# A change to a kernel

A Trainium2 kernel in Tile. Each change is traced through the code before it is run; then its result is given, and at the end why.

## The inputs

From the reference program:

~~~python
kernel_name = 'mk_conv_preact_d2_conv_nchw384_25aa02'
def setup_inputs(seed: int = 0):
    np.random.seed(seed)
    _w = jnp.asarray
    def _rec_inputs():
        import jax
        import jax.numpy as jnp
        _gk = jax.random.key(seed)
        x = -0.0001538 + 1 * jax.random.normal(jax.random.fold_in(_gk, 1), (4, 384, 64, 64), jnp.float32)
        return x
    x = _rec_inputs()
    def _L0_conv_setup():
        import jax, jax.numpy as jnp
        import numpy as np
        DIM = 384
        D_STATE = 16
        D_CONV = 4
        EXPAND = 2
        D_INNER = EXPAND * DIM
        DT_RANK = DIM // 16
        B_SZ, H_SP, W_SP = (4, 64, 64)
        def _silu(v):
            return v * jax.nn.sigmoid(v)
        key = jax.random.key(seed)
        ks = jax.random.split(key, 12)
        s = lambda k, shape, scale: jax.random.normal(k, shape, dtype=jnp.float32) * scale
        x = jax.random.normal(ks[0], (B_SZ, DIM, H_SP, W_SP), dtype=jnp.float32)
        inputs = {'x': x, 'ln_w': jnp.ones((DIM,), jnp.float32), 'ln_b': jnp.zeros((DIM,), jnp.float32), 'in_proj_w': s(ks[1], (2 * D_INNER, DIM), DIM ** (-0.5)), 'conv_w': s(ks[2], (D_INNER, 1, D_CONV), D_CONV ** (-0.5)), 'conv_b': s(ks[3], (D_INNER,), 0.02), 'x_proj_w': s(ks[4], (DT_RANK + 2 * D_STATE, D_INNER), D_INNER ** (-0.5)), 'dt_w': s(ks[5], (D_INNER, DT_RANK), DT_RANK ** (-0.5)), 'dt_b': s(ks[6], (D_INNER,), 0.5) - 4.0, 'A_log': jnp.log(jnp.broadcast_to(jnp.arange(1, D_STATE + 1, dtype=jnp.float32), (D_INNER, D_STATE))), 'D': jnp.ones((D_INNER,), jnp.float32), 'out_proj_w': s(ks[7], (DIM, D_INNER), D_INNER ** (-0.5))}
        return inputs
    _L0_conv_all = _L0_conv_setup()
    _L0_conv_in = {k: v for k, v in _L0_conv_all.items() if k in ('ln_w', 'ln_b', 'in_proj_w', 'conv_w', 'conv_b', 'x_proj_w', 'dt_w', 'dt_b', 'A_log', 'D', 'out_proj_w', )}
    del _L0_conv_all
    def _L1_conv_setup():
        import jax, jax.numpy as jnp
        import numpy as np
        K, P, S, HEADS = (3, 1, 2, 12)
        key = jax.random.key(seed)
        ks = jax.random.split(key, 6)
        B, C, H, W = (8, 384, 64, 64)
        k4h = K ** 4 * HEADS
        return {'x': jax.random.normal(ks[0], (B, C, H, W), jnp.float32), 'attn_w': jax.random.normal(ks[1], (k4h, C), jnp.float32) * 0.02, 'attn_b': jnp.zeros((k4h,), jnp.float32), 'conv_w': jax.random.normal(ks[2], (K * K * C, C), jnp.float32) * np.sqrt(2.0 / (K * K * C)), 'proj_w': jax.random.normal(ks[3], (C, C), jnp.float32) * 0.02, 'proj_b': jnp.zeros((C,), jnp.float32)}
    _L1_conv_all = _L1_conv_setup()
    _L1_conv_in = {k: v for k, v in _L1_conv_all.items() if k in ('attn_w', 'attn_b', 'conv_w', 'proj_w', 'proj_b', )}
    del _L1_conv_all
    return {
        "x": x,
        "L0_conv_ln_w": _L0_conv_in["ln_w"],
        "L0_conv_ln_b": _L0_conv_in["ln_b"],
        "L0_conv_in_proj_w": _L0_conv_in["in_proj_w"],
        "L0_conv_conv_w": _L0_conv_in["conv_w"],
        "L0_conv_conv_b": _L0_conv_in["conv_b"],
        "L0_conv_x_proj_w": _L0_conv_in["x_proj_w"],
        "L0_conv_dt_w": _L0_conv_in["dt_w"],
        "L0_conv_dt_b": _L0_conv_in["dt_b"],
        "L0_conv_A_log": _L0_conv_in["A_log"],
        "L0_conv_D": _L0_conv_in["D"],
        "L0_conv_out_proj_w": _L0_conv_in["out_proj_w"],
        "L1_conv_attn_w": _L1_conv_in["attn_w"],
        "L1_conv_attn_b": _L1_conv_in["attn_b"],
        "L1_conv_conv_w": _L1_conv_in["conv_w"],
        "L1_conv_proj_w": _L1_conv_in["proj_w"],
        "L1_conv_proj_b": _L1_conv_in["proj_b"],
    }
~~~

## The kernel

This version passes the check below. Parts that the changes do not touch are left out, as marked.

~~~python
from contextlib import ExitStack
import concourse.bass as bass
import concourse.tile as tile
from concourse import mybir
from concourse._compat import with_exitstack
F32 = mybir.dt.float32
AF = mybir.ActivationFunctionType
ALU = mybir.AluOpType
AX = mybir.AxisListType
P = 128
C = 384
NCB = C // P
DI = 768
NJ = DI // P
NS = 16
RK = 24
KC = 4
TM = 241
CG = 32
NQ = DI // CG
NG = NS // 4
HEADS = 12
HD = C // HEADS
KK = 9
GW = 11
NR = 4
ROWS = 2 * NR + 1
EXP_LN = "natural_log_exp_and_others"
class InOrder:
# ... lines 30 to 33 left out
        self.last = None
        self.before = []
# ... lines 36 to 45 left out
    def behind(self, later, ins):
        self.tc.add_manual_dep(later, ins.name, self.NEXT, reason="program order")
    def apart(self, calls):
        first = self.last
# ... lines 50 to 57 left out
        self.before = group[:-1]
# ... lines 59 to 63 left out
    for cb in range(n):
        ve.bn_aggr(mv[:, cb, :], st[cb])
    yield False
    ps = psum.tile([P, 2, TM], F32, tag="mm", name="pm")
    for cb in range(n):
# ... lines 69 to 73 left out
    ps = psum.tile([P, 2, TM], F32, tag="mm", name="pv")
    for cb in range(n):
        pe.matmul(ps[:, 0, 0:1], blk, mv[:, cb, 1:2], start=(cb == 0), stop=False)
    for cb in range(n):
# ... lines 78 to 84 left out
def mamba_layer(ctx, tc, x, w, x1, sc1, bi1, bi4, consts, early, behind):
    nc = tc.nc
    B, _, L = x.shape
    blk4, ident, eps, one = consts
    W = early.W
    pe, ve, ae, gp, sp = (
        InOrder(tc, e) for e in (nc.tensor, nc.vector, nc.scalar, nc.gpsimd, nc.sync)
    )
    wp = ctx.enter_context(tc.tile_pool(name="wp", bufs=1))
    small = ctx.enter_context(tc.tile_pool(name="small", bufs=2))
    io = ctx.enter_context(tc.tile_pool(name="io", bufs=1))
# ... lines 96 to 98 left out
    front = fronts.enter_context(tc.tile_pool(name="front", bufs=1, side="right"))
    cross = ctx.enter_context(tc.tile_pool(name="cross", bufs=2))
    rep = ctx.enter_context(tc.tile_pool(name="rep", bufs=3))
    scan = ctx.enter_context(tc.tile_pool(name="scan", bufs=6))
    back = fronts.enter_context(tc.tile_pool(name="back", bufs=2, side="right"))
    xo = back.tile([P, NCB, 2 * ROWS - 1, W + 1], F32, tag="xo", name="xo", bufs=1)
    dram = ctx.enter_context(tc.tile_pool(name="dscr", bufs=3, space=bass.MemoryType.DRAM))
    pmm = ctx.enter_context(tc.tile_pool(name="pmm", bufs=2, space=bass.MemoryType.PSUM))
    pbb = ctx.enter_context(tc.tile_pool(name="pbb", bufs=1, space=bass.MemoryType.PSUM))
    pda = ctx.enter_context(tc.tile_pool(name="pda", bufs=1, space=bass.MemoryType.PSUM))
    py = ctx.enter_context(tc.tile_pool(name="py", bufs=1, space=bass.MemoryType.PSUM))
    def load(name, shape, pool=wp):
        t = pool.tile(shape, F32, tag=name, name=name)
        sp.dma_start(t, w[name])
        return t
    mhalf = wp.tile([P, 1], F32, tag="mhalf", name="mhalf")
    gp.memset(mhalf, -0.5)
    XT = 242
# ... lines 117 to 121 left out
        n, cb = divmod(i, NCB)
# ... lines 123 to 131 left out
        n, cb = divmod(i, NCB)
        ve.bn_stats(xstats[b][:, cb, n, :], xs)
    norms = []
    def x_coeffs(b):
# ... lines 136 to 140 left out
        def parts():
# ... lines 142 to 144 left out
            pb = pmm.tile([P, 2, TM], F32, tag="mm", name="pb")
# ... lines 146 to 193 left out
        for cb in range(NCB):
# ... lines 195 to 198 left out
    chunks = [(b, ci, t0, min(TM, L - t0)) for b in range(B) for ci, t0 in enumerate(range(0, L, TM))]
    NC = -(-L // TM)
    NU = NQ // 2
# ... lines 202 to 205 left out
    live = {}
# ... lines 207 to 216 left out
        c.ps = pmm.tile([P, 2, TM], F32, tag="mm", name="ps_ln")
        for cb in range(NCB):
# ... lines 219 to 230 left out
    def f_square(c, room=None):
        t, u = c.t, c.u
        if room is None and c is live.get(2):
            room = xo.rearrange("p cb r w -> p cb (r w)")[:, :, 2 * XT :]
        if room is None:
            room = front.tile([P, NJ, KC - 1 + TM], F32, tag="xb", name="sq")
# ... lines 237 to 240 left out
        c.ps = pmm.tile([P, 2, TM], F32, tag="mm", name="ps_var")
        for cb in range(NCB):
# ... lines 243 to 245 left out
        ae.activation(v, v, AF.Ln, bias=eps)
    def f_pow(c):
        v = c.ps[:, 0, : c.t]
        ae.activation(v, v, AF.Exp, scale=-0.5)
# ... lines 250 to 261 left out
        pp = pmm.tile([P, 2, TM], F32, tag="mm", name="ps_in")
# ... lines 263 to 290 left out
    def f_conv(c, jj):
# ... lines 292 to 294 left out
        c.xc.append(cross.tile([P, 2, 1 + TM], F32, tag=f"xc{jj}", name="xc"))
        c.cv = pp = pmm.tile([P, 2, TM], F32, tag="mm", name="ps_cv")
# ... lines 297 to 337 left out
        px = pmm.tile([P, 2, TM], F32, tag="mm", name="ps_xd")
# ... lines 339 to 356 left out
        pp = pmm.tile([P, 2, TM], F32, tag="mm", name="ps_dt")
# ... lines 358 to 391 left out
        c.pl[jj] = pmm.tile([P, 2, TM], F32, tag="mm", name="ps_lg")
# ... lines 393 to 400 left out
    def at(f, *args):
# ... lines 402 to 417 left out
    def v_norm(ch, cb):
        if (i := NEW.get(ch + 1)) is not None:
            c = early.pairs[i][0]
            rows = xo[:, cb, c.lo :, 1 : W + 1]
# ... lines 422 to 430 left out
    def v_fetch(q, cb):
        early.wq[q, cb] = back.tile([P, C], F32, tag="wq", name="wq", bufs=4)
# ... lines 433 to 440 left out
    def v_item(ch, n):
# ... lines 442 to 445 left out
        pv = pmm.tile([P, 2, TM], F32, tag="mm", name="ps_v").rearrange("p a b -> p (a b)")[:, :C]
        for cb in range(NCB):
# ... lines 448 to 455 left out
        early.v = back.tile([P, C], F32, tag="v", name="v", bufs=1)
# ... lines 457 to 466 left out
    plan = {
# ... lines 468 to 490 left out
        (16, LATE): [at(f_dt, 2), at(f_plog, 0)],
        (17, EARLY): [f_spread],
        (17, LATE): [at(f_plog, 1)],
        (18, EARLY): [at(f_dtx, 0)],
        (18, READY): [at(f_plog, 2), at(f_dtx, 1), f_log],
        (19, READY): [at(f_dtx, 2)],
# ... lines 497 to 507 left out
    behinds = {
        (0, SCAN): [at(v_item, 0)],
        (1, READY): [at(v_next, 0)],
        (2, EARLY): [at(v_item, 1)],
        (3, POOL): [at(v_next, 1)],
        (4, SCAN): [at(v_item, 2)],
        (5, POOL): [at(v_next, 2)],
        (5, LATE): [at(v_item, 3)],
        (7, EARLY): [at(v_next, 3)],
        (8, SCAN): [at(v_load, 0)],
        (8, LATE): [at(v_item, 4)],
        (9, POOL): [at(v_load, 1)],
        (9, MID): [at(v_next, 4)],
        (10, READY): [at(v_load, 2)],
        (10, LATE): [at(v_norm, 0)],
        (11, EARLY): [v_begin],
        (11, MID): [at(v_norm, 1), at(v_norm, 2)],
    }
    def chunk(k):
        if k not in live:
            c = live[k] = Chunk()
            c.b, c.ci, c.t0, c.n = chunks[k]
            c.t, c.last = TM, live.get(k - 1)
# ... lines 531 to 539 left out
    def parts(s, when):
# ... lines 541 to 545 left out
        for k in range(s // NU + 3, s // NU - 4, -1):
            if 0 <= k < len(chunks):
                r = s - NU * (k - 2)
# ... lines 549 to 551 left out
                for part in plan.get((r, when), []) + ends.get((r - 3 * NU, when), []):
                    part(chunk(k))
        for part in behinds.get((s % NU, when), []):
            part(s // NU)
    das = [pda.tile([P, 1024], F32, tag=f"da{i}", name=f"da{i}") for i in range(2)]
    for da in das:
# ... lines 558 to 561 left out
    class Unit:
        def __init__(self, n):
            k, m = divmod(n, NU)
# ... lines 565 to 570 left out
            self.first = h == 0
    def unit(n):
        if not 0 <= n < NU * len(chunks):
# ... lines 574 to 577 left out
    def s_fetch(n):
        u, u2 = unit(n), unit(n + 1)
        dxr = rep.tile([P, 2, 496], F32, tag="dxr", name="dxr")[:, :, : 2 * TM]
        for r in range(4):
            sp.dma_start(dxr[CG * r : CG * (r + 1)], u.c.dxd[u.j].rearrange("c (a i) t -> c a (i t)", a=2))
        dxr = dxr.rearrange("p a (i t) -> p a i t", i=2)
        u.dxr, u2.dxr = dxr[:, 0], dxr[:, 1]
    def s_fetch_dt(n):
        u, u2 = unit(n), unit(n + 1)
        u.dtr = u2.dtr = rep.tile([P, 4, TM], F32, tag="dtr", name="dtr", bufs=2)
        for r in range(4):
            sp.dma_start(u.dtr[CG * r : CG * (r + 1)], u.c.dtd[u.j])
    def s_inputs(u):
# ... lines 591 to 597 left out
        gp.tensor_mul(
            u.h4[:, :, ND:, 1:],
            u.dxr[:, :, :t].unsqueeze(2).to_broadcast([P, 2, NG - ND, t]),
            c.bc[0][:, :, :t].unsqueeze(1).to_broadcast([P, 2, NG - ND, t]),
        )
    def s_inputs2(u):
        t = u.t
        ve.tensor_mul(
            u.h4[:, :, :ND, 1:],
            u.dxr[:, :, :t].unsqueeze(2).to_broadcast([P, 2, ND, t]),
            bp[:, :, :t].unsqueeze(1).to_broadcast([P, 2, ND, t]),
        )
    def s_decay(u, k):
        da, seg = das[k], u.seg
        def state(g):
            return lambda: ae.activation(
                da[:, g * seg + 1 : (g + 1) * seg],
                u.dtr[:, u.i0 + k, : u.t],
                AF.Exp,
                scale=aneg[:, u.q0 + k, g : g + 1],
            )
        ae.apart([state(g) for g in range(NG)])
    def s_scan(u, k):
        hk = u.h[:, k * NG * u.seg : (k + 1) * NG * u.seg]
        ve.tensor_tensor_scan(hk, das[k][:, : NG * u.seg], hk, 0.0, ALU.mult, ALU.add)
    def s_carry(u):
        ae.copy(u.h4[:, :, :, 0:1], u.st[:, u.q0 : u.q0 + 2, :].unsqueeze(3))
    def s_save(u):
        ae.copy(u.st[:, u.q0 : u.q0 + 2, :].unsqueeze(3), u.h4[:, :, :, TM:])
    def s_outputs(u):
        gp.tensor_mul(
            u.h4[:, :, :, :TM], u.h4[:, :, :, :TM], u.c.bc[1].unsqueeze(1).to_broadcast([P, 2, NG, TM])
        )
    def s_sum(u, u2):
# ... lines 632 to 635 left out
        for i in range(4):
            own = slice(CG * i, CG * (i + 1))
            pe.matmul(
                y[own, :t], ddiag[:, u.j, own], c.xc[u.j // 2][:, u.j % 2, :TM], start=True, stop=False, skip_group_check=True
# ... lines 640 to 657 left out
    def e_load(c):
        c.lo = 1 if c.ci == 0 else 0
        c.xr = io.tile([P, NCB, XT], F32, tag="xr", name="xr")
        sp.dma_start(c.xr[:, :, c.lo : TM], e_tokens(c, x))
    def e_project(c, cb):
        lo = c.lo
        po = pmm.tile([P, 2, TM], F32, tag="mm", name="ps_out")
        pe.matmul(po[:, 0, lo:], ident, c.xr[:, cb, lo:TM], start=True, stop=False)
# ... lines 666 to 669 left out
        ae.activation(c.xr[:, cb, lo:TM], po[:, 0, lo:], AF.Identity, accum_out=c.sums[:, cb : cb + 1])
    def e_mean(c):
        n = TM - c.lo
        if c.ci == 0:
            st1[c.b] = small.tile([P, NC, 3], F32, tag="st1", name="st1")
            gp.memset(st1[c.b][:, 0:1, 0:1], float(NCB * n))
            gp.memset(st1[c.b][:, 1:, 0:1], float(NCB * TM))
        ae.activation(
# ... lines 678 to 680 left out
            scale=1.0 / (NCB * n),
            accum_out=st1[c.b][:, c.ci, 1:2],
        )
    def e_store(c):
        n = TM - c.lo
        ae.activation(
            c.zs[:, :NCB, :n],
            c.xr[:, :, c.lo : TM],
            AF.Square,
            scale=-1.0,
# ... lines 691 to 693 left out
        sp.dma_start(e_tokens(c, x1), c.xr[:, :, c.lo : TM])
        if c.ci == NC - 1:
            b = c.b
            made = group_norm_coeffs(
                pe, ve, ae, gp, small, pmm, blk4, mhalf, [st1[b].rearrange("p a s -> p (a s)")], sc1[:, b : b + 1], bi1[:, b : b + 1]
            )
            def parts():
                yield from made
                ae.mul(bi4[:, b : b + 1], bi1[:, b : b + 1], 4.0)
            norms.append([parts(), False])
    first, second, third = chunk(0), chunk(1), chunk(2)
    spare = xo.rearrange("p cb r w -> p cb (r w)")
    f_load(first)
    f_load(second)
    sp.dma_start(win[:, :, DI:], w["win"][:, :, DI:])
    ssum = load("ssum", [P, CG])
    dvec = load("dvec", [P, NJ])
    wout = load("wout", [P, NJ, NCB, P])
    x_coeffs(0)
    while norms:
        norm_part(norms[0][1])
    w_taps(0, 2)
    f_mean(first)
    w_bias(0, 2)
    f_center(first)
    f_load(third)
    f_square(first)
    f_var(first)
    w_bias(2, 3)
    f_root(first)
    f_pow(first)
    w_bias(3, NJ)
    f_scale(first)
# ... lines 727 to 729 left out
    f_x(first, 0)
    f_mean(second)
    ve.reduce_sum(cws, cw, AX.X)
# ... lines 733 to 735 left out
    f_x(first, 1)
    f_square(second, spare[:, :, XT:])
    f_conv(first, 0)
# ... lines 739 to 741 left out
    f_x(first, 2)
    f_scale(second)
    f_conv(first, 1)
    f_conv(first, 2)
    f_silu(first)
    w_bias(NJ, 2 * NJ)
    w_scale(1)
    f_bc(first)
    f_xd(first)
    f_spread(first)
    for jj in range(NJ // 2):
        f_dt(first, jj)
    f_b(first)
    for jj in range(NJ // 2):
        f_plog(first, jj)
        f_dtx(first, jj)
    f_log(first)
    ae.activation(aneg, aneg, AF.Exp)
# ... lines 760 to 762 left out
    for jj in range(NJ // 2):
        f_z(first, jj)
    pending = []
    front_end = NU * (len(chunks) - 1) - 1
    for s in range(-4, NU * (len(chunks) + 2)):
        k, m = divmod(s, NU)
# ... lines 769 to 772 left out
        parts(s, EARLY)
        if m % 4 == 3 or s >= NU * len(chunks):
# ... lines 775 to 777 left out
        if (u := unit(s - 3)) is not None and not u.first and u.j % 2:
            s_gate(u)
        parts(s, READY)
        b, ci = chunks[k][:2] if 0 <= k < len(chunks) else (B, 0)
        if b + 1 < B:
            n, e = divmod(NU * ci + m - 3, NU // 2)
            if e == 0 and 0 < n <= NCB * NX:
                x_stat(b + 1, n - 1, pending.pop())
            if e == 1 and 0 <= n < NCB * NX:
                pending.append(x_load(b + 1, n))
            if e == 2 and n == NCB * NX:
                x_coeffs(b + 1)
        for i in range(2):
            if (u := unit(s)) is not None:
                s_scan(u, i)
            if i == 1:
                parts(s, SCAN)
            if (u := unit(s + 1)) is not None:
                if i == 0:
                    s_carry(u)
                s_decay(u, i)
            if i == 0 and (u := unit(s - 1)) is not None:
                s_save(u)
        if (u := unit(s - 1)) is not None:
            s_outputs(u)
        norm_part(True)
        parts(s, POOL)
        if (u := unit(s + 2)) is not None:
            s_inputs(u)
        if (u := unit(s - 2)) is not None and not u.first:
            s_sum(unit(s - 3), u)
        parts(s, MID)
        parts(s, LATE)
# ... lines 811 to 818 stand in the diff
        NT = H // (2 * NR)
        self.i, self.W = i, W
        self.b, self.t = divmod(i, NT)
        self.first, self.last = self.t == 0, self.t == NT - 1
        self.lo = 1 if self.first else 0
        self.vin, self.ain, self.bd = {}, {}, {}
        self.vd = None
    def load(self, sp, x1, xr):
        c, W = self, self.W
        for cb in range(NCB):
            sp.dma_start(
                xr[:, cb, c.lo :, :],
                x1[c.b, :, (2 * NR * c.t + c.lo - 1) * W : (2 * NR * c.t + ROWS - 1) * W].rearrange(
                    "(p cb) (r w) -> p cb r w", cb=NCB, w=W
                )[:, cb],
            )
        self.xr = xr
    def pixels(self, gp, ae, xp, sc1, bi1):
        c, W, b = self, self.W, self.b
        gp.memset(xp[:, 0, :, :, 0:1], 0.0)
        if c.first:
            gp.memset(xp[:, :, :, 0, :], 0.0)
        for kj in range(3):
            j0 = 1 if kj == 0 else 0
            w0 = 2 * j0 + kj - 1
            for odd in range(2):
                r0 = 1 if odd else 2 * c.lo
                i0 = NR + 1 if odd else c.lo
                i1 = ROWS if odd else NR + 1
                ae.activation(
                    xp[:, kj, :, i0:i1, j0:],
                    c.xr[:, :, r0:ROWS:2, w0 : W - 2 + kj : 2],
                    AF.Identity,
                    bias=bi1[:, b : b + 1],
                    scale=sc1[:, b : b + 1],
                )
            yield
        c.xf = xp.rearrange("p kj cb r w -> p kj cb (r w)")
    def pixel(self, q):
        ki, kj = divmod(q, 3)
        row = (0, NR + 1, 1)[ki]
        return self.xf[:, kj, :, row * self.NW : (row + NR) * self.NW]
    def pool(self, ve, t2, t3):
        self.t2 = t2
        ve.tensor_add(t2, self.pixel(4), self.pixel(5))
        ve.tensor_add(t3, self.pixel(7), self.pixel(8))
        ve.tensor_add(t2, t2, t3)
    def pool_rows(self, gp, ae, t2, t3, sc, bi4):
        self.t2 = t2
        b = self.b
        gp.tensor_add(t3, self.xr[:, :, 1 : ROWS - 1 : 2, :], self.xr[:, :, 2:ROWS:2, :])
        cells = t3.rearrange("p cb i (j k) -> p (cb i) j k", k=2)
        gp.tensor_add(t2.rearrange("p cb (i j) -> p (cb i) j", i=NR), cells[:, :, :, 0], cells[:, :, :, 1])
        ae.activation(t2, t2, AF.Identity, bias=bi4[:, b : b + 1], scale=sc[:, b : b + 1])
    def weights(self, pe, ve, ae, sp, psa, pool, wa, ab, ad, gp=None):
        HO = HEADS * KK
        NH = HO * KK // 2
        at = pool.tile([P, 2 * NH], F32, tag="at", name="at")
        def scores(h):
            for cb in range(NCB):
                pe.matmul(
                    psa[:, h, :NH],
                    self.t2[:, cb, :],
                    wa[:, cb, h * NH : (h + 1) * NH],
                    start=(cb == 0),
                    stop=(cb == NCB - 1),
                )
        scores(0)
        if gp is not None:
            yield
        scores(1)
        yield
        ve.scalar_tensor_tensor(
            at.rearrange("p (h a) -> p h a", h=2),
            psa[:, :, :NH],
            0.25,
            ab.rearrange("p (h a) -> p h a", h=2),
            ALU.mult,
            ALU.add,
        )
        qs = at.rearrange("p (q a) -> p q a", q=KK)
        mx = pool.tile([P, HO], F32, tag="mx", name="mx", bufs=1)
        ve.reduce_max(mx, at.rearrange("p (q a) -> p a q", q=KK), AX.X)
        if gp is not None:
            yield
        ve.tensor_sub(qs, qs, mx.unsqueeze(1).to_broadcast([P, KK, HO]))
        if gp is None:
            yield
        ae.activation(at, at, AF.Exp, scale=float(HD) ** -0.5)
        if gp is not None:
            yield
        rs = pool.tile([P, HO], F32, tag="rs", name="rs1", bufs=1)
        ve.reduce_sum(rs, at.rearrange("p (q a) -> p a q", q=KK), AX.X)
        ve.reciprocal(rs, rs)
        if gp is not None:
            yield
        (gp or ve).tensor_mul(qs, qs, rs.unsqueeze(1).to_broadcast([P, KK, HO]))
        if gp is not None:
            yield
        sp.dma_start(ad[: P * KK, :].rearrange("(p q) a -> p (q a)", q=KK), at)
    def values(self, pe, wv, q, ps):
        pix = self.pixel(q)
        for cb in range(NCB):
            pe.matmul(ps, pix[:, cb, :], wv[:, cb, q, :], start=(cb == 0), stop=(cb == NCB - 1))
class Early:
    def __init__(self, tiles, nt, tokens, batches):
        chunks = -(-tokens // TM)
        self.W = tiles[0].W
        self.tiles, self.starts, self.wq, self.pairs = [], [], {}, []
        start = 0
        for c, c2 in zip(tiles[::2], tiles[1::2]):
            start = max(start, chunks * (c.b + 1) + 3)
            if start + 4 > chunks * batches - 1:
                break
            self.tiles += [c, c2]
            self.pairs.append((c, c2))
            self.starts.append(start)
            start += 4
@with_exitstack
def outlook_layer(ctx, tc, x1, w, out, sc1, bi1, bi4, weights, ready, tiles):
    nc = tc.nc
    B, _, H, W = out.shape
    NW = W // 2
    HO = HEADS * KK
    NGW = 3
    VQ = 3
    STEPS = (
        ("load", -14, -2), ("pixels", -11, -1), ("h0", -10, 0), ("h1", -9, 1), ("max", -8, 1),
        ("exp", -7, 1), ("sum", -6, 2), ("mul", -5, 2), ("store", -4, 3),
    )
    START = (
        ("load", -8, -2), ("pixels", -5, -1), ("h0", -4, 0), ("h2", -4, 0), ("max", -4, 0),
        ("exp", -4, 0), ("sum", -3, 1), ("mul", -3, 1), ("store1", -2, 2),
    )
# ... lines 953 to 969 stand in the diff
        c.load(sp, x1, io.tile([P, NCB, ROWS, W], F32, tag="xr", name="xr", bufs=4))
    def p_pixels(c):
        t2 = act.tile([P, NCB, NR * NW], F32, tag="t2", name="t2")
        if c.vd is not None:
            t3 = act.tile([P, VQ, C], F32, tag="vst", name="t3", bufs=3).rearrange("p q c -> p (q c)")
# ... lines 975 to 982 stand in the diff
    def p_weights(c):
        psa = pa.tile([P, 2, 512], F32, tag="psa", name="psa")
        c.made = c.weights(pe, ve, ae, sp, psa, act, wa, ab, ads[c.i % len(ads)], gp if c.vd is not None else None)
        if c.vd is None:
            next(c.made)
            next(c.made)
    def p_values(c, q):
        if c.vd is not None:
            return
        if q % VQ == 0:
            c.vst = act.tile([P, VQ, C], F32, tag="vst", name="vst", bufs=3)
        psv = pv.tile([P, 512], F32, tag="pv", name="psv")
        c.values(pe, wv, q, psv[:, :C])
        ae.copy(c.vst[:, q % VQ, :], psv[:, :C])
        if q % VQ == VQ - 1:
            sp.dma_start(
# ... lines 999 to 1005 stand in the diff
        sp.dma_start(dst[:, :full, :], src[row : row + full * n, :].rearrange("(g p) a -> p g a", p=n))
        if full < NGW:
            sp.dma_start(dst[: src.shape[0] - row - full * n, full, :], src[row + full * n :, :])
        return dst
    def p_fetch_weights(c, r):
        c.ain[r] = fetch(c, r, "ain", HO, ads[c.i % len(ads)])
    def p_fetch_values(c, r):
        c.vin[r] = fetch(c, r, "vin", C, vds[c.i % 2] if c.vd is None else c.vd)
# ... lines 1014 to 1020 stand in the diff
            for g in range(mine):
                gp.tensor_mul(
                    bd[:, g],
                    c.ain[r][:, g : g + 1, :].to_broadcast([n, GW, HO]),
                    own.unsqueeze(2).to_broadcast([n, GW, HO]),
                )
        for k in range(GW * part // parts, GW * (part + 1) // parts):
            ae.mul(bd[:, mine:, k, :], c.ain[r][:, mine:], own[:, k : k + 1])
    def p_attend(c, r):
        c.ps = ps = pt.tile([P, NCB, 512], F32, tag="ps", name="ps")
        for g in range(NGW):
            nw = min(GW, NW - g * GW)
            n = nw * KK
            for hg in range(NCB):
                for i in range(4):
                    k = 4 * hg + i
                    pe.matmul(
                        ps[HD * i : HD * (i + 1), hg, g * GW * KK : g * GW * KK + n],
                        c.vin[r][:n, g, k * HD : (k + 1) * HD],
                        c.bd[r][:n, g, :nw, k * KK : (k + 1) * KK],
                        start=True,
# ... lines 1042 to 1048 stand in the diff
            gp.memset(fold[:, :, 1:, :], 0.0)
            gp.tensor_copy(fold[:, :, 0, :], tiles[c.i - 1].fold[:, :, ROWS - 1, :])
    def p_fold(c, r):
        for hg in range(NCB):
            src = c.ps[:, hg, : NW * KK].rearrange("p (w ki kj) -> p ki w kj", ki=3, kj=3)
            dst = c.fold[:, hg, 2 * r : 2 * r + 3, 0:W].rearrange("p ki (w kj) -> p ki w kj", kj=2)
            ve.tensor_add(dst, dst, src[:, :, :, 0:2])
            dst = c.fold[:, hg, 2 * r : 2 * r + 3, 2 : W + 1 : 2]
            ve.tensor_add(dst, dst, src[:, :, :, 2])
    def p_project(c, r0, r1, size):
        if r0 == c.lo:
            c.ot = io.tile([P, NCB, ROWS, W], F32, tag="ot", name="ot", bufs=1)
        step = size // W
        y0 = 2 * NR * c.t - 1
        for cb in range(NCB):
            for q0 in range(r0, r1, step):
                q1 = min(r1, q0 + step)
                n = (q1 - q0) * W
                pso = pv.tile([P, 512], F32, tag="pv", name="pso")
                for cc in range(NCB):
                    pe.matmul(
                        pso[:, :n],
                        wpr[:, cc, cb, :],
                        c.fold[:, cc, q0:q1, 1 : W + 1],
                        start=(cc == 0),
                        stop=(cc == NCB - 1),
                    )
                ve.scalar_tensor_tensor(
                    c.ot[:, cb, q0:q1, :],
                    pso[:, :n].rearrange("p (r w) -> p r w", w=W),
                    pb[:, cb : cb + 1],
                    c.xr[:, cb, q0:q1, :],
# ... lines 1081 to 1083 left out
                if q1 == r1:
                    stores.append(lambda cb=cb: sp.dma_start(
# ... lines 1086 to 1088 left out
                yield
    def tile_at(i):
        return tiles[i] if 0 <= i < len(tiles) else None
    def ahead(old, mid, r):
        return (old, r) if r < NR else (mid, r - NR)
    when = {}
    def due(t, kind, c):
        when.setdefault((max(t, -NR), kind), []).append(c)
    for c in tiles:
        n = NR * c.i
        if c in ready:
            continue
        if c.vd is None:
            due(n - 8, "load", c)
            due(n - 6, "pixels", c)
            due(n - 4, "weights", c)
        else:
            for kind, t, first in STEPS if c.i > 1 else START:
                due(max(n + t + (2 if kind == "load" and tiles[c.i + 1].vd is None else 0), first + 2 * (c.i - 1)), kind, c)
    def run(t, kind, do):
        for c in when.get((t, kind), []):
            do(c)
    step = lambda c: next(c.made, None)
    projects, stores = iter(()), []
    for i in range(-1, len(tiles)):
        mid, old = tile_at(i + 1), tile_at(i)
# ... lines 1115 to 1121 stand in the diff
            if old and r + 1 < NR:
                p_fetch_values(old, r + 1)
            run(t, "store1", step)
            if r == 0:
                if (done := tile_at(i - 1)) and done is not tiles[-1]:
                    projects = p_project(done, done.lo, ROWS if done.last else 2 * NR, (320 if done.last else 256) if even else 512)
                if old:
                    p_clear(old)
            run(t, "weights", p_weights)
            c, k = ahead(old, mid, r + 2)
            if c:
                p_fetch_weights(c, k)
            if even:
                while stores:
                    stores.pop(0)()
            run(t, "store", step)
            run(t, "load", p_load)
# ... lines 1139 to 1144 stand in the diff
                if c:
                    p_blocks(c, k, n, len(qs))
                if mid and mid not in ready:
                    p_values(mid, q)
            run(t, "weights", step)
            run(t, "h0", p_weights)
            run(t, "h1", step)
            if even:
                next(projects, None)
            else:
                for _ in projects:
                    pass
                while stores:
                    stores.pop(0)()
            if old:
                p_attend(old, r)
                p_fold(old, r)
            if even and r in (0, 1):
                next(projects, None)
            run(t, "h0", step)
            run(t, "h2", step)
            run(t, "pixels", p_pixels)
            run(t, "max", step)
            run(t, "exp", step)
            run(t, "sum", step)
            run(t, "mul", step)
            if old is tiles[-1] and r > 0:
                for _ in p_project(old, (old.lo, 4, 6)[r - 1], (4, 6, ROWS)[r - 1], 512):
# ... lines 1173 to 1233 stand in the diff
    x = w["x"]
    B, _, H, W = x.shape
    dram = ctx.enter_context(tc.tile_pool(name="dram", bufs=1, space=bass.MemoryType.DRAM))
    cp = ctx.enter_context(tc.tile_pool(name="cp", bufs=1))
    x1 = dram.tile([B, C, H * W], F32, tag="x1", name="x1")
    blk4 = cp.tile([P, P], F32, tag="blk4", name="blk4")
    nc.sync.dma_start(blk4, w["blk4"])
    ident = cp.tile([P, P], F32, tag="ident", name="ident")
    nc.sync.dma_start(ident, w["ident"])
    eps = cp.tile([P, 1], F32, tag="eps", name="eps")
    nc.gpsimd.memset(eps, 1e-5)
    one = cp.tile([P, 1], F32, tag="one", name="one")
    nc.gpsimd.memset(one, 1.0)
    sc1 = cp.tile([P, B], F32, tag="sc1", name="sc1")
    bi1 = cp.tile([P, B], F32, tag="bi1", name="bi1")
    consts = (blk4, ident, eps, one)
    bi4 = cp.tile([P, B], F32, tag="bi4", name="bi4")
    weights, ready = {}, []
    NT = H // (2 * NR)
    tiles = [OutlookTile(i, H, W) for i in range(B * NT)]
# ... lines 1254 to 1260 stand in the diff
        except StopIteration:
            pass
        started.append(True)
    started = []
    mamba_layer(tc, x.rearrange("b c h w -> b c (h w)"), w, x1, sc1, bi1, bi4, consts, early, behind)
    outlook_layer(tc, x1, w, out, sc1, bi1, bi4, weights, ready, tiles)
def layouts(inputs):
    import numpy as np
    g = {k: np.asarray(v) for k, v in inputs.items()}
    c = np.ascontiguousarray
    def inner(v):
        v = v.reshape(NJ, P, *v.shape[1:])
        return c(np.swapaxes(v, 0, 1))
    a = {}
    a["x"] = c(g["x"])
    a["lnw"] = c(g["L0_conv_ln_w"].reshape(P, NCB))
    a["lnb"] = c(g["L0_conv_ln_b"].reshape(P, NCB))
    a["win"] = c(g["L0_conv_in_proj_w"].T.reshape(P, NCB, 2 * DI))
    a["cw"] = inner(g["L0_conv_conv_w"].reshape(DI, KC))
    a["cbias"] = inner(g["L0_conv_conv_b"])
    wx = g["L0_conv_x_proj_w"]
    full = lambda v, lo, hi: np.concatenate(
        [np.zeros((lo, v.shape[1]), v.dtype), v, np.zeros((hi - lo - v.shape[0], v.shape[1]), v.dtype)], 0
    )
    a["wx"] = inner(c(full(np.concatenate([wx[RK:], wx[:RK]], 0), 0, P).T))
# ... lines 1286 to 1291 left out
    wa = g["L1_conv_attn_w"].reshape(HEADS * KK, KK, C).swapaxes(0, 1).reshape(-1, C)
    a["wa"] = c(wa.T.reshape(P, NCB, -1))
    ab = g["L1_conv_attn_b"].reshape(HEADS * KK, KK).T.reshape(1, -1)
    a["ab"] = c(np.repeat(ab, P, 0))
    a["wv"] = c(g["L1_conv_conv_w"].reshape(KK, C, C).transpose(2, 0, 1).reshape(P, NCB, KK, C))
    wpr = g["L1_conv_proj_w"].T.reshape(NCB, P, P, NCB)
    a["wpr"] = c(wpr.transpose(1, 0, 3, 2))
    a["pb"] = c(g["L1_conv_proj_b"].reshape(P, NCB))
    f = np.float32
    a["ident"] = np.eye(P, dtype=f)
    a["avg"] = np.full((P, P), 1.0 / C, f)
# ... lines 1303 to 1308 left out
    a["own"] = np.repeat(np.eye(GW, dtype=f), KK, 0)
    a["ssum"] = (r[:, None] % CG == np.arange(CG)[None, :]).astype(f)
    return a
def kernel(**inputs):
    import concourse.bacc as bacc
    from concourse.bass_utils import run_bass_kernel_spmd
    arrays = {f"in_{k}": v for k, v in layouts(inputs).items()}
    nc = bacc.Bacc("TRN2", target_bir_lowering=False, num_devices=1)
    w = {
        k[3:]: nc.dram_tensor(k, v.shape, F32, kind="ExternalInput").ap() for k, v in arrays.items()
    }
    out = nc.dram_tensor("out", arrays["in_x"].shape, F32, kind="ExternalOutput").ap()
# ... lines 1321 to 1324 left out
~~~

## The check

Each version is built for the chip and then run in the instruction-level simulator with its race detector on. The run must end, and the outputs must be finite and agree with the reference within bounds. A version can fail by a data race, a semaphore race, a deadlock, NaN or inf, wrong values, a read of memory that it has not written, or a refusal by the build. The simulator fills memory that was never written with NaN and refuses most reads of bytes that still belong to an earlier tile. Tile gives a tile its slot at its first write; tiles of one tag take their slots in the order in which the code first writes them, while other ready work may be reordered; a deadlock over slots is found when the kernel is built.

## Change 1, to the kernel above

~~~diff
--- before.py
+++ after.py
@@ -811,8 +811,7 @@
         if s == front_end:
             fronts.close()
         if s >= front_end:
-            over = das[0] if s >= NU * len(chunks) - 1 else None
-            behind(lambda: pmm.tile([P, 2, TM], F32, tag="mm", name="psv").rearrange("p a b -> p (a b)"), over)
+            behind(lambda: pmm.tile([P, 2, TM], F32, tag="mm", name="psv"), s >= NU * len(chunks) - 1)
 class OutlookTile:
     def __init__(self, i, H, W):
         self.NW = W // 2
@@ -953,17 +952,20 @@
     pe, ve, ae, gp, sp = (
         InOrder(tc, e) for e in (nc.tensor, nc.vector, nc.scalar, nc.gpsimd, nc.sync)
     )
-    wa, ab, wv, wpr, pb, own, vds, ads = (
-        weights[name] for name in ("wa", "ab", "wv", "wpr", "pb", "own", "vds", "ads")
-    )
+    wa, ab, wv, own, vds, ads = (weights[name] for name in ("wa", "ab", "wv", "own", "vds", "ads"))
     io = ctx.enter_context(tc.tile_pool(name="io1", bufs=3))
     act = ctx.enter_context(tc.tile_pool(name="act1", bufs=2))
+    hot = ctx.enter_context(tc.tile_pool(name="hot1", bufs=2))
+    far = ctx.enter_context(tc.tile_pool(name="far1", bufs=2))
+    wp = ctx.enter_context(tc.tile_pool(name="wp1", bufs=1))
+    wpr = wp.tile([P, NCB, NCB, P], F32, tag="wpr", name="wpr")
+    pb = wp.tile([P, NCB], F32, tag="pb", name="pb")
     pa = ctx.enter_context(tc.tile_pool(name="pa", bufs=1, space=bass.MemoryType.PSUM))
     pv = ctx.enter_context(tc.tile_pool(name="pv", bufs=3, space=bass.MemoryType.PSUM))
     pt = ctx.enter_context(tc.tile_pool(name="pt", bufs=1, space=bass.MemoryType.PSUM))
     def p_load(c):
-        if c.vd is not None and c.i % 3 == 0 and tiles[c.i + 3].vd is not None:
-            xr = act.tile([P, 3, NCB, ROWS, NW], F32, tag="xp", name="xr")
+        if c.vd is not None and c.i % 3 == 0 and tiles[c.i + 2].vd is not None:
+            xr = far.tile([P, 3, NCB, ROWS, NW], F32, tag="xp", name="xr")
             xr = xr.rearrange("p k cb r w -> p (k cb r w)")[:, : NCB * ROWS * W]
             c.load(sp, x1, xr.rearrange("p (cb r w) -> p cb r w", cb=NCB, w=W))
             return
@@ -975,8 +977,8 @@
             t3 = t3[:, : NCB * NR * W].rearrange("p (cb i j) -> p cb i j", cb=NCB, j=W)
             c.pool_rows(gp, ae, t2, t3, sc1, bi4)
             return
-        t3 = act.tile([P, NCB, NR * NW], F32, tag="t3", name="t3", bufs=1)
-        xp = act.tile([P, 3, NCB, ROWS, NW], F32, tag="xp", name="xp")
+        t3 = far.tile([P, NCB, NR * NW], F32, tag="t3", name="t3", bufs=1)
+        xp = far.tile([P, 3, NCB, ROWS, NW], F32, tag="xp", name="xp")
         for _ in c.pixels(gp, ae, xp, sc1, bi1):
             pass
         c.pool(ve, t2, t3)
@@ -999,7 +1001,7 @@
                 vds[c.i % 2][: P * KK, :].rearrange("(p q) c -> p q c", q=KK)[:, q - VQ + 1 : q + 1, :], c.vst
             )
     def fetch(c, r, name, width, src):
-        dst = act.tile([GW * KK, NGW, width], F32, tag=name, name=name, bufs=3)
+        dst = hot.tile([GW * KK, NGW, width], F32, tag=name, name=name, bufs=3)
         n = GW * KK
         row = r * NW * KK
         full = min(NGW, (src.shape[0] - row) // n)
@@ -1014,7 +1016,7 @@
     def p_blocks(c, r, part, parts):
         n = GW * KK
         if part == 0:
-            c.bd[r] = act.tile([n, NGW, GW, HO], F32, tag="bd", name="bd")
+            c.bd[r] = hot.tile([n, NGW, GW, HO], F32, tag="bd", name="bd")
         bd = c.bd[r]
         mine = 1 + r % 2
         if part == 0:
@@ -1042,7 +1044,7 @@
                         stop=True,
                     )
     def p_clear(c):
-        c.fold = fold = act.tile([P, NCB, ROWS, W + 2], F32, tag="fold", name="fold")
+        c.fold = fold = hot.tile([P, NCB, ROWS, W + 2], F32, tag="fold", name="fold")
         if c.first:
             gp.memset(fold, 0.0)
         else:
@@ -1115,7 +1117,7 @@
         even = mid is not None and (mid in ready or mid.vd is not None)
         for r in range(NR):
             t = NR * i + r
-            if i < 0 and r == 3:
+            if i < 0 and r == 0:
                 p_fetch_values(mid, 0)
             if old and r == 0 and i > 0:
                 p_fetch_values(old, 0)
@@ -1139,6 +1141,8 @@
             if t == 1:
                 for c in ready:
                     p_load(c)
+                sp.dma_start(wpr, w["wpr"])
+                sp.dma_start(pb, w["pb"])
             c, k = ahead(old, mid, r + 1)
             qs = ((0, 1, 2), (3, 4), (5, 6), (7, 8))[r]
             for n, q in enumerate(qs):
@@ -1173,61 +1177,100 @@
                     pass
                 while stores:
                     stores.pop(0)()
-def outlook_before(ctx, tc, w, x1, H, W, sc1, bi4, dram, weights, ready, tiles):
+def outlook_before(ctx, tc, w, x1, H, W, sc1, bi1, bi4, dram, weights, ready, tiles, last):
     nc = tc.nc
     pe, ve, ae, gp, sp = (
         InOrder(tc, e) for e in (nc.tensor, nc.vector, nc.scalar, nc.gpsimd, nc.sync)
     )
     NW = W // 2
     HO = HEADS * KK
+    na = HO * KK
+    NH = na // 3
     wp = ctx.enter_context(tc.tile_pool(name="wv1", bufs=1, side="right"))
-    wv = weights["wv"] = wp.tile([P, NCB, KK, C], F32, tag="wv", name="wv")
-    t2 = wp.tile([P, NCB, NR * NW], F32, tag="t2", name="t2")
+    shapes = {"wv": [P, NCB, KK, C], "wa": [P, NCB, na], "ab": [P, na], "own": [GW * KK, GW]}
+    for name, shape in shapes.items():
+        weights[name] = wp.tile(shape, F32, tag=name, name=name)
+    wv, wa, ab = (weights[name] for name in ("wv", "wa", "ab"))
     c = tiles[0]
     ready.append(c)
+    vds = weights["vds"] = [dram.tile([P * KK + KK, C], F32, tag=f"vd{i}", name=f"vd{i}") for i in range(2)]
+    ads = weights["ads"] = [dram.tile([P * KK + KK, HO], F32, tag=f"ad{i}", name=f"ad{i}") for i in range(3)]
     with tc.tile_pool(name="before", bufs=1, side="right") as early:
-        c.load(sp, x1, early.tile([P, NCB, ROWS, W], F32, tag="xr", name="xr"))
-        zero = early.tile([KK, C], F32, tag="zero", name="zero")
-        gp.memset(zero, 0.0)
-        vds = weights["vds"] = [dram.tile([P * KK + KK, C], F32, tag=f"vd{i}", name=f"vd{i}") for i in range(2)]
-        ads = weights["ads"] = [dram.tile([P * KK + KK, HO], F32, tag=f"ad{i}", name=f"ad{i}") for i in range(3)]
-        for v in vds:
-            sp.dma_start(v[P * KK :, :], zero)
-        for v in ads:
-            sp.dma_start(v[P * KK :, :], zero[:, :HO])
-        for q in range(KK):
+        pixels = lambda: early.tile([P, 3, NCB, ROWS, NW], F32, tag="xp", name="xp")
+        rows = lambda: early.tile([P, NCB, ROWS, W], F32, tag="xr", name="xr")
+        staged = lambda: early.tile([P, C], F32, tag="v", name="v1", bufs=3)
+        at = early.tile([P, na], F32, tag="at", name="at")
+        mx = early.tile([P, HO], F32, tag="mx", name="mx")
+        rs = early.tile([P, HO], F32, tag="rs", name="rs1")
+        t2 = early.tile([P, NCB, NR * NW], F32, tag="t2", name="t2")
+        def load_wv(q):
             sp.dma_start(wv[:, :, q, :], w["wv"][:, :, q, :])
-            if q % 2:
-                psum, over = yield
-        c.pool_rows(gp, ae, t2, early.tile([P, NCB, NR, W], F32, tag="t3", name="t3"), sc1, bi4)
-        yield
-    wp = ctx.enter_context(tc.tile_pool(name="wp1", bufs=1, side="right"))
-    na = HO * KK
-    shapes = {
-        "wa": [P, NCB, na],
-        "ab": [P, na],
-        "wpr": [P, NCB, NCB, P],
-        "pb": [P, NCB],
-        "own": [GW * KK, GW],
-    }
-    for name, shape in shapes.items():
-        weights[name] = wp.tile(shape, F32, tag=name, name=name)
-    for cb in range(NCB):
-        sp.dma_start(weights["wa"][:, cb], w["wa"][:, cb])
-    for name in ("ab", "wpr", "pb", "own"):
-        sp.dma_start(weights[name], w[name])
-    while True:
-        psum, over = yield
-        if over is not None:
-            break
-    parts = c.weights(
-        pe, ve, ae, sp, over.rearrange("p (h a) -> p h a", h=2), wp, weights["wa"], weights["ab"], ads[0]
-    )
-    next(parts)
-    for _ in range(4):
-        yield
-    next(parts)
-    next(parts, None)
+        def values(i, q):
+            v = staged()
+            psv = room().rearrange("p a b -> p (a b)")[:, :C]
+            last[i].values(pe, wv, q, psv)
+            ae.copy(v, psv)
+            ae.dma_start(last[i].vd.rearrange("(p q) c -> p q c", q=KK)[:, q, :], v)
+        def scores(h):
+            psa = room().rearrange("p a b -> p (a b)")[:, :NH]
+            for cb in range(NCB):
+                pe.matmul(
+                    psa, t2[:, cb, :], wa[:, cb, h * NH : (h + 1) * NH], start=(cb == 0), stop=(cb == NCB - 1)
+                )
+            ae.mul(at[:, h * NH : (h + 1) * NH], psa, 0.25)
+        def put(i):
+            for _ in last[i].pixels(gp, ae, pixels(), sc1, bi1):
+                pass
+        def first(n):
+            if n == 0:
+                zero = staged()[:KK]
+                gp.memset(zero, 0.0)
+                c.load(sp, x1, rows())
+                sp.dma_start(wa[:, 0], w["wa"][:, 0])
+                for v in vds:
+                    sp.dma_start(v[P * KK :, :], zero)
+                for v in ads:
+                    sp.dma_start(v[P * KK :, :], zero[:, :HO])
+            if n == 1:
+                sp.dma_start(wa[:, 1], w["wa"][:, 1])
+                sp.dma_start(wa[:, 2], w["wa"][:, 2])
+            if n == 2:
+                t3 = pixels().rearrange("p k cb r w -> p (k cb r w)")[:, : NCB * NR * W]
+                c.pool_rows(gp, ae, t2, t3.rearrange("p (cb i j) -> p cb i j", cb=NCB, j=W), sc1, bi4)
+            for q in {1: (0,), 2: (1,), 3: (2,), 4: (3,), 5: (4,), 6: (5,), 7: (6,), 8: (7,), 9: (8,)}.get(n, ()):
+                load_wv(q)
+            if 3 <= n < 6:
+                scores(n - 3)
+            if n == 3:
+                last[0].load(sp, x1, rows())
+            if n == 10:
+                sp.dma_start(ab, w["ab"])
+                sp.dma_start(weights["own"], w["own"])
+        def softmax():
+            qs = at.rearrange("p (q a) -> p q a", q=KK)
+            ve.tensor_add(at, at, ab)
+            ve.reduce_max(mx, at.rearrange("p (q a) -> p a q", q=KK), AX.X)
+            ve.tensor_sub(qs, qs, mx.unsqueeze(1).to_broadcast([P, KK, HO]))
+            ae.activation(at, at, AF.Exp, scale=float(HD) ** -0.5)
+            ve.reduce_sum(rs, at.rearrange("p (q a) -> p a q", q=KK), AX.X)
+            ve.reciprocal(rs, rs)
+            ve.tensor_mul(qs, qs, rs.unsqueeze(1).to_broadcast([P, KK, HO]))
+            sp.dma_start(ads[0][: P * KK, :].rearrange("(p q) a -> p (q a)", q=KK), at)
+        done = []
+        GROUP = {4: (("put", 0),), 5: ((0, 0),), 6: ((0, 1),), 7: ((0, 2),), 8: ((0, 3), (0, 4)), 9: ((0, 5),), 10: ((0, 6), (0, 7)), 11: ((0, 8), ("load", 1)), 12: (("put", 1),), 13: (), 14: (), 15: (), 16: (), 21: ((1, 0), (1, 1), (1, 2), (1, 3),(1, 4), (1, 5), (1, 6),(1, 7), (1, 8)), 22: ()}
+        for n in range(max(GROUP) + 1):
+            room, over = yield
+            first(n)
+            for item in GROUP.get(n, ()):
+                if item[0] == "put":
+                    put(item[1])
+                elif item[0] == "load":
+                    last[item[1]].load(sp, x1, rows())
+                else:
+                    values(*item)
+            if over and not done:
+                done.append(n)
+                softmax()
 @with_exitstack
 def layers(ctx, tc, w, out):
     nc = tc.nc
@@ -1254,7 +1297,10 @@
     early = Early(tiles, NT, H * W, B)
     for i, c in enumerate(early.tiles):
         c.vd = dram.tile([P * KK, C], F32, tag=f"ve{i}", name=f"ve{i}")
-    later = outlook_before(ctx, tc, w, x1, H, W, sc1, bi4, dram, weights, ready, tiles)
+    last = tiles[len(early.tiles) : 3 * NT]
+    for i, c in enumerate(last):
+        c.vd = dram.tile([P * KK, C], F32, tag=f"vl{i}", name=f"vl{i}")
+    later = outlook_before(ctx, tc, w, x1, H, W, sc1, bi1, bi4, dram, weights, ready, tiles, last)
     def behind(*room):
         try:
             later.send(room if started else None)
~~~

### Trace

1. The diff, in order.
- `behind` now gets a lambda giving a raw `pmm` tag "mm" tile and a boolean. `das[0]` is no longer passed.
- `outlook_layer` drops wpr/pb from `weights`. It adds pools hot1, far1 and wp1, holding ain/vin/bd/fold, xp/t3 and wpr/pb.
- `p_load` tests `tiles[c.i + 2]` and uses far "xp".
- The first `p_fetch_values(mid, 0)` moves from r=3 to r=0. The wpr/pb DMAs come at t==1.
- `outlook_before` is rewritten: wv/wa/ab/own in wv1 (right side), pool "before", values for `last`, scores in thirds, and its own softmax.
- `layers` adds `last` with DRAM tiles vl0, vl1.

2. Counts. NT=8, 32 tiles, chunks per batch = ceil(4096/241) = 17, NU=12. `Early` starts are 20,24,28,32, then 37,41,45,49, then 54,58,62. The next is 66, and 70>67 breaks. That makes 11 pairs, so tiles 0..21, and `last` = tiles[22:24] = 22 and 23, both of batch 2. Every GROUP index (0 or 1) exists in `last`.

3. Generator protocol. front_end = 12*67-1 = 803. The first call sends None and stops at the first yield with n=0, so body n runs at s = 804+n. The loop reaches s=839, and the last body n=22 falls at s=826. The `with` then closes inside the loop, and later sends raise StopIteration, which is caught. Is softmax reached? `over` is true from s=815, which is n=11, so it runs once there. Closed by `if over and not done`.

4. Tile 0 scores. wa[:,0] is loaded at n=0 and wa[:,1], wa[:,2] at n=1. x1 rows are loaded at n=0 and `pool_rows` fills t2 at n=2. `scores(0..2)` run at n=3,4,5 with NH=972/3=324, and three slices cover 972 columns of `at`. One PSUM tile is 2*241=482 words = 1928 B, so 324 fits in one bank. `ab` arrives at n=10 and is read at n=11. The arithmetic is 0.25*psa + ab, then max, exp, sum and reciprocal, as in `weights`. The result goes to ads[0], which tile 0 fetches through `ads[c.i % len(ads)]`.

5. wv before values. `load_wv(q)` runs at n=q+1. values(0,q) runs at n=5,6,7,8,8,9,10,10,11 for q=0..8. The closest is q=8: load at n=9, use at n=11. Tile 23's nine values come at n=21. All reads follow writes in trace order.

6. Single-slot tags in "before". xr: tile 0 (n=0, last read n=2), tile 22 (n=3, read n=4), tile 23 (n=11, read n=12). xp: t3 at n=2, put(0) at n=4 read until n=11, put(1) at n=12 read at n=21. Does anything read an older tile after the next is written? `last[0].pixel` is last used at n=11, before put(1) at n=12. `xr` of tile 22 is rewritten by `p_load` before the later `pool_rows`. `xf` is set because `put` exhausts the generator. Closed.

7. x1 and coefficients of batch 2. Their last chunk is 50 and its store is traced well before s=804. `e_store` queues sc1/bi1 for b=2, and `norm_part(True)` runs every step. Tile 23 reads rows 55..63 of x1, inside the tensor. Zero padding: neither tile is `first`, and column 0 of kj=0 is cleared by the memset.

8. Zero tails. `staged()[:KK]` is [9,384], memset whole, then sent to the last 9 rows of each vds and ads. At r=3 ain takes rows 864..1160, which is 297 = 3*99, so the tail is needed and written. For vd of 1152 rows, full = 288//99 = 2 and the remaining 90 rows go to group 2. `p_attend` reads n=10*9=90 there. No unwritten read.

9. Pool "mm", two slots, now also used by `room()`. Could both be held when `room()` is called? `e_project` writes and reads its tile within one call. The front-end parts of chunk 67 that take an "mm" tile end by r=23. The remaining holder is `group_norm_coeffs` of batch 3, started from `e_store(67)` at s>=816, possibly near n=21 (s=825), which asks for nine tiles. Its "pm" and "pv" lifetimes lie in lines left out. One held slot still lets the nine cycle through the other, since each is copied at once by `ae.copy(v, psv)`. The same generator for earlier batches runs between front-end parts that allocate "mm", which makes holding both across a yield unlikely. The point cannot be fully closed.

10. `ae.dma_start` is a DMA from the scalar queue. DMA sources here are SBUF and the destination is DRAM, plain F32, which is HWDGE work that the Trainium skill allows from ACT. Tile supplies the wait from `ae.copy(v, psv)`. PSUM is read by ScalarE only. GpSimd touches only SBUF in `pool_rows` and the memsets.

11. Main loop with 24 vd tiles. `p_load` uses far "xp" for 0,3,...,21; for i=21, tiles[23].vd is set. Tile 21 loads at t=84-14=70 and is projected in i=22 (t 88..91). Tile 24's pixels at t=90 take tile 18's slot; tile 25's at t=94 take tile 21's, already free. io "xr", four slots: order ...,16,17,19,20,22,23,24,25. Tile 22 (t=74) needs 16 done (i=17), 23 (t=80) needs 17 (i=18, t<=75), 24 (t=88) needs 19 (t<=83), 25 (t=92) needs 20 (t<=87). All hold.

12. Transition of `even`. At i=22, mid=23 has vd; six `next(projects)` cover 3*2 pieces. At i=23 `even` is false and one store of tile 21 is still in `stores` while `p_project(22)` first writes the one-slot "ot". Is that a cycle? The store sits behind only earlier sp work and its earlier VectorE write, so it can issue while VectorE waits. Closed.

13. wpr/pb: DMA at t==1 (i=0), first matmul use in `p_project` of tile 0 at i=1. Written before read. `p_fetch_values(tile 0, 0)` at r=0 of i=-1 only takes vin slot 0 sooner; the later two fit in three slots.

14. SBUF in the outlook phase, bytes per partition. Right: wv 41472 + wa 11664 + ab 3888 + own 44 = 57068. io1 27648+6912=34560; act1 3072+13824+7776+864=25536; hot1 3888+13824+28512+14256=60480; far1 1536+20736=22272; wp1 4620. Sum 204536, plus about 1.2 KB of cp, below about 208 KiB. The scan phase holds 57068 plus "before" 10368+6912+4608+3888+864+1536=28176, so 85244 on the right. The older peak was about 68000. The left pools' sizes are partly left out, so that total cannot be formed. The right side did hold win-sized front tiles and xo (13260) earlier.

15. Weighing. No ordering, shape or lifetime fault was found. Two points stay open: the 17 KB growth on the right during the scan tail, and the "mm" slots near s=825. The riskiest new access is the reuse of one "xp" slot by put(1), closed by GROUP placing (0,8) at 11 and put at 12. The forecast is a pass, with a build refusal for space or a slot deadlock as the alternatives.

Verdict before the run: it passes the check (chance of passing: 73 in 100).

### Result

The version passed the check. It also gave the right result on a Trainium2 chip.

## Why change 1 passed

A near version deadlocked:

~~~text
DeadlockException: Deadlock detected!
Tile v1_45213 (needed by I-45218, InstTensorCopy from kernel.py::39) is waiting for a slot of tag 'v' of pool 'before' (bufs=2); all of that tag's slots are held by v1_45201, v1_45207.
Tile psv_45239 (needed by I-45240, InstMatmult from kernel.py::39) is waiting for a slot of tag 'mm' of pool 'pmm' (bufs=2); all of that tag's slots are held by psv_45214, psv_45233.
If the tiles on a line above must be live at the same time, raise bufs= for their tag or give some of them another tag.
  line 1381, in kernel: with tile.TileContext(nc) as tc:
~~~

From that version to this one (the hunks that bear on the fault; 8 others are left out):

~~~diff
--- before.py
+++ after.py
@@ -1197,10 +1199,9 @@
         pixels = lambda: early.tile([P, 3, NCB, ROWS, NW], F32, tag="xp", name="xp")
         rows = lambda: early.tile([P, NCB, ROWS, W], F32, tag="xr", name="xr")
-        staged = lambda: early.tile([P, C], F32, tag="v", name="v1", bufs=2)
+        staged = lambda: early.tile([P, C], F32, tag="v", name="v1", bufs=3)
         at = early.tile([P, na], F32, tag="at", name="at")
         mx = early.tile([P, HO], F32, tag="mx", name="mx")
         rs = early.tile([P, HO], F32, tag="rs", name="rs1")
         t2 = early.tile([P, NCB, NR * NW], F32, tag="t2", name="t2")
-        stores = []
         def load_wv(q):
             sp.dma_start(wv[:, :, q, :], w["wv"][:, :, q, :])
@@ -1210,5 +1211,5 @@
             last[i].values(pe, wv, q, psv)
             ae.copy(v, psv)
-            stores.append(lambda: sp.dma_start(last[i].vd.rearrange("(p q) c -> p q c", q=KK)[:, q, :], v))
+            ae.dma_start(last[i].vd.rearrange("(p q) c -> p q c", q=KK)[:, q, :], v)
         def scores(h):
             psa = room().rearrange("p a b -> p (a b)")[:, :NH]
@@ -1258,19 +1258,7 @@
             sp.dma_start(ads[0][: P * KK, :].rearrange("(p q) a -> p (q a)", q=KK), at)
         done = []
-        GROUP = {
-            5: (("put", 0),),
-            6: ((0, 0), (0, 1)),
-            7: ((0, 2), (0, 3), ("load", 1)),
-            8: ((0, 4), (0, 5)),
-            9: ((0, 6), (0, 7)),
-            10: ((0, 8), ("put", 1)),
-            11: ((1, 0), (1, 1), (1, 2)),
-            12: ((1, 3), (1, 4), (1, 5)),
-            13: ((1, 6), (1, 7), (1, 8)),
-        }
+        GROUP = {4: (("put", 0),), 5: ((0, 0),), 6: ((0, 1),), 7: ((0, 2),), 8: ((0, 3), (0, 4)), 9: ((0, 5),), 10: ((0, 6), (0, 7)), 11: ((0, 8), ("load", 1)), 12: (("put", 1),), 13: (), 14: (), 15: (), 16: (), 21: ((1, 0), (1, 1), (1, 2), (1, 3),(1, 4), (1, 5), (1, 6),(1, 7), (1, 8)), 22: ()}
         for n in range(max(GROUP) + 1):
             room, over = yield
-            while stores:
-                stores.pop(0)()
             first(n)
             for item in GROUP.get(n, ()):
@@ -1284,6 +1272,4 @@
                 done.append(n)
                 softmax()
-        while stores:
-            stores.pop(0)()
 @with_exitstack
 def layers(ctx, tc, w, out):
~~~

The easiest place to break is the "v" tag of pool `before`. At n=21 nine `values(1, q)` calls pass through three slots.

The line that keeps it right is `ae.dma_start(last[i].vd...[:, q, :], v)`, directly after `ae.copy(v, psv)`. For the `values` tiles, each slot's last reader is traced before the next `staged()` tile is written, on the same in-order `ae`. No slot waits for something behind a blocked copy.

The near version had `bufs=2`, three values in each of its last groups, and `stores.append(lambda: sp.dma_start(...))`, popped after the next `yield` or, for the last group, after the loop. The message fits this. v1_45201 and v1_45207 hold both slots, and I-45218 waits to write v1_45213. Because that copy cannot run, psv_45214 stays held; psv_45233 takes the other "mm" slot and psv_45239 waits.

The deferred stores stand on `sp` behind DMAs that likely need `ae` work queued after the blocked copy. For the group at n=11 the printed one is softmax's store of `at`, which needs `ae.activation(at, at, AF.Exp, ...)`. The message names the slots, not this last link or the group.

The deciding rule is tag slots plus `InOrder` program order, from the code and the message. Which single edit suffices, `bufs=3`, the smaller early groups or the `ae` store, is not run.

The trace in hindsight. The forecast was right. Steps 9 and 10 come nearest to deciding it: "each is copied at once by `ae.copy(v, psv)`", and the store is on the scalar queue. Neither counts the "v" slots; step 6 covers only single-slot tags, so nine tiles over `bufs=3` went untested.

Step 5, "The closest is q=8", is incomplete: q=7 loads at n=8 and is used at n=10, the same distance of two.

The recounts of tiles 22 and 23, s=804+n, 204536, 28176 and 85244 hold. The result settles the open doubts of steps 9 and 14, the "mm" slots and the space. Step 9 rested on left-out lines (the coefficient code and the end of the `plan`), step 14 on unseen left pools, and step 12 partly on the `sp` order.

To carry over. When a staging tile is stored by DMA, compare the tiles written before the first store is traced with the tag's bufs. If the store is deferred to an in-order queue, check whether that queue waits on the engine whose copy needs the slot.
